# A change to a kernel

A Trainium2 kernel in Tile. Each change is traced through the code before it is run; then its result is given, and at the end why.

## The reference

~~~python
import numpy as np
import jax
import jax.numpy as jnp
def _softmax(x, axis=-1):
    return jax.nn.softmax(x, axis=axis)
def _gelu(x):
    return jax.nn.gelu(x, approximate=True)
def _silu(x):
    return jax.nn.silu(x)
def _sigmoid(x):
    return jax.nn.sigmoid(x)
def _layernorm(x, axis=-1, eps=1e-5):
    m = jnp.mean(x, axis=axis, keepdims=True)
    v = jnp.var(x, axis=axis, keepdims=True)
    return (x - m) / jnp.sqrt(v + eps)
def _scatter_add(tgt, idx, src, axis=0):
    return tgt.at[idx].add(src)
def _segment_sum(src, seg, n):
    return jax.ops.segment_sum(src, seg, n)
kernel_name = 'mk_adj_resnorm_d1_adj_512_30ed13'
def setup_inputs(seed: int = 0):
    np.random.seed(seed)
    _w = jnp.asarray
    def _rec_inputs():
        import jax
        import jax.numpy as jnp
        _gk = jax.random.key(seed)
        x = -0.0002928 + 1 * jax.random.normal(jax.random.fold_in(_gk, 1), (4096, 512), jnp.float32)
        _w = (1.0 + jnp.arange(4096, dtype=jnp.float32)) ** -0.5
        _w = _w / _w.mean()
        _pij = jnp.clip(0.00390625 * _w[:, None] * _w[None, :], 0.0, 1.0)
        _a = jax.random.uniform(jax.random.fold_in(_gk, 2), (4096, 4096)) < _pij
        _a = jnp.logical_or(_a, jnp.eye(4096, dtype=bool))
        _af = _a.astype(jnp.float32)
        _af = _af * jax.random.uniform(jax.random.fold_in(_gk, 3), (4096, 4096), jnp.float32, 0.05, 1e+09)
        adj = _af
        return x, adj
    x, adj = _rec_inputs()
    def _L0_gnn_setup():
        import jax, jax.numpy as jnp
        import numpy as np
        N_HEADS = 4
        N_HIDDEN = 512
        SLOPE = 0.01
        NEG = -1000000000.0
        key = jax.random.key(seed)
        k1, k2, k3, k4 = jax.random.split(key, 4)
        N, F_IN = (8192, 512)
        h = jax.random.normal(k1, (N, F_IN), dtype=jnp.float32)
        W = jax.random.normal(k2, (F_IN, N_HIDDEN * N_HEADS), dtype=jnp.float32) * 0.05
        a = jax.random.normal(k3, (N_HEADS, 2 * N_HIDDEN, 1), dtype=jnp.float32) * 0.05
        adj_mat = jnp.where(jax.random.uniform(k4, (N, N)) < 0.01, 0.0, NEG).astype(jnp.float32)
        return {'h': h, 'adj_mat': adj_mat, 'W': W, 'a': a}
    _L0_gnn_all = _L0_gnn_setup()
    _L0_gnn_in = {k: v for k, v in _L0_gnn_all.items() if k in ('W', 'a', )}
    del _L0_gnn_all
    return {
        "x": x,
        "adj": adj,
        "L0_gnn_W": _L0_gnn_in["W"],
        "L0_gnn_a": _L0_gnn_in["a"],
    }
def reference(x, adj, L0_gnn_W, L0_gnn_a):
    import jax
    import jax.numpy as jnp
    def _L0_gnn_ref(h, adj_mat, W, a):
        import jax, jax.numpy as jnp
        import numpy as np
        N_HEADS = 4
        N_HIDDEN = 512
        SLOPE = 0.01
        NEG = -1000000000.0
        N = h.shape[0]
        ht = (h @ W).reshape(N, N_HEADS, N_HIDDEN).transpose(1, 0, 2)
        a_src = a[:, :N_HIDDEN, 0]
        a_dst = a[:, N_HIDDEN:, 0]
        src = jnp.einsum('hnd,hd->hn', ht, a_src)
        dst = jnp.einsum('hnd,hd->hn', ht, a_dst)
        e = jax.nn.leaky_relu(src[:, :, None] + dst[:, None, :], SLOPE) + adj_mat[None]
        att = jax.nn.softmax(e, axis=-1)
        h_prime = jnp.einsum('hij,hjd->hid', att, ht)
        return h_prime.mean(axis=0)
    x = _layernorm(x + _L0_gnn_ref(x, adj, L0_gnn_W, L0_gnn_a), axis=-1)
    return x
~~~

## The kernel

This version passes the check below.

~~~python
from contextlib import ExitStack
import concourse.bass as bass
import concourse.tile as tile
from concourse import mybir
from concourse.bass import ds, ts
from concourse.masks import make_identity
from concourse._compat import with_exitstack
F32 = mybir.dt.float32
BF16 = mybir.dt.bfloat16
U32 = mybir.dt.uint32
I32 = mybir.dt.int32
AF = mybir.ActivationFunctionType
OP = mybir.AluOpType
AX = mybir.AxisListType
SLOPE = 0.01
EPS = 1e-5
LOWEST = -3.4028234663852886e38
HINTED = tuple(getattr(mybir.EngineType, name) for name in ("PE", "Activation", "DVE", "Pool"))
P = 128
C = 512
E = 32
E_EARLY = 16
E_LAST = 64
EARLY = 18
LAST = 4
SKIP = 8192
TABLED = range(1, 21)
@with_exitstack
def gat_resnorm_kernel(
    ctx: ExitStack,
    tc: tile.TileContext,
    x: bass.AP,
    adj: bass.AP,
    W: bass.AP,
    a: bass.AP,
    out: bass.AP,
):
    nc = tc.nc
    N, D = x.shape
    H = a.shape[0]
    KB = D // P
    NB = N // P
    ctx.enter_context(tc.manual_schedule())
    keep = ctx.enter_context(tc.tile_pool(name="keep", bufs=1))
    ident = keep.tile([P, P], F32, name="ident")
    n_bad = keep.tile([1, NB], I32, name="n_bad")
    any_bad = keep.tile([1, 1], I32, name="any_bad")
    leading_rows(tc, x, adj, W, a, out, ident, n_bad, any_bad)
    flag = nc.values_load(any_bad[0:1, 0:1], min_val=0, max_val=N)
    with tc.If(flag > 0, preferred_fallthrough_block=True, label="general"):
        general(tc, x, adj, W, a, out, ident, n_bad)
@with_exitstack
def leading_rows(ctx, tc, x, adj, W, a, out, ident, n_bad, any_bad):
    nc = tc.nc
    N, D = x.shape
    H = a.shape[0]
    KB, NB = D // P, N // P
    RB = NB - 1
    AHEAD = 5
    Q = 4
    PIECES = 4
    LATE = NB - Q
    BEHIND = LATE - Q
    landing = ctx.enter_context(tc.tile_pool(name="landing", bufs=1))
    landing.tile([P, 56], F32, name="pad")
    hold = landing.tile([P, NB, D], F32, name="hold")
    a_rows = landing.tile([2 * H, D], F32, name="a_rows")
    adj_pool = ctx.enter_context(tc.tile_pool(name="adj_pool", bufs=AHEAD + 1))
    y_pool = ctx.enter_context(tc.tile_pool(name="y_pool", bufs=6))
    lead_pool = ctx.enter_context(tc.tile_pool(name="lead_pool", bufs=1))
    LEADS = (8, 8, LAST)
    once = ctx.enter_context(tc.tile_pool(name="once", bufs=1))
    small = ctx.enter_context(tc.tile_pool(name="small", bufs=5))
    rows = ctx.enter_context(tc.tile_pool(name="rows", bufs=2))
    psum = ctx.enter_context(tc.tile_pool(name="psum", bufs=5, space=bass.MemoryType.PSUM))
    adj_rows = adj[P:, :].rearrange("(p nb) m -> nb p m", nb=RB)
    spans = ((E_EARLY, 0, EARLY), (E, EARLY, NB - LAST), (E_LAST, NB - LAST, NB))
    adj_segs = {e: adj.rearrange("n (s e) -> (n s) e", e=e) for e, _, _ in spans}
    x_rows = x[P:, :].rearrange("(p nb) d -> p nb d", nb=RB)
    out_rows = out[P:, :].rearrange("(p nb) d -> p nb d", nb=RB)
    w_blocks = W.rearrange("(p kb) (h d) -> p (kb h) d", p=P, h=H)
    w_at = NB - KB * H
    w_sum = once.tile([P, KB, D], F32, name="w_sum")
    adj_t = {}
    def pieces(ib):
        return PIECES if ib == NB - 1 else 2 if ib >= LATE else 1
    def load_adj(ib):
        if 0 <= ib < NB:
            t = adj_t[ib] = adj_pool.tile([P, N], F32, name="adj_t")
            n = pieces(ib)
            for k in range(n):
                rows_of = adj_rows[ib - 1] if ib else adj[:P, :]
                nc.sync.dma_start(t[:, ts(k, N // n)], rows_of[:, ts(k, N // n)])
    def load_x(lo, n):
        if lo == 0:
            nc.sync.dma_start(hold[:, 0, :], x[:P, :])
            lo, n = 1, n - 1
        if n:
            nc.sync.dma_start(hold[:, ds(lo, n), :], x_rows[:, ds(lo - 1, n), :])
    def load_w(kb, n):
        nc.sync.dma_start(hold[:, ds(w_at + kb * H, n * H), :], w_blocks[:, ds(kb * H, n * H), :])
    load_adj(0)
    for s in range(2):
        for h in range(0, H, H // 2):
            nc.scalar.dma_start(
                a_rows[ds(s * H + h, H // 2), :], a[ds(h, H // 2), ts(s, D), :].rearrange("h d o -> h (d o)")
            )
    for kb in range(0, KB, 2):
        load_w(kb, 2)
        load_adj(kb // 2 + 1)
    load_x(0, 1)
    for ib in range(KB // 2 + 1, AHEAD):
        load_adj(ib)
    load_x(1, Q - 1)
    make_identity(nc, ident)
    first = once.tile([P, NB], U32, name="first")
    for e, lo, hi in spans:
        if lo == 0:
            nc.gpsimd.iota(first[:, 0:1], pattern=[[0, 1]], base=0, channel_multiplier=N // e)
            lo = 1
        nc.gpsimd.iota(
            first[:, lo:hi], pattern=[[N // e, hi - lo]], base=(P + lo - 1) * N // e,
            channel_multiplier=RB * N // e,
        )
    ones = once.tile([P, P], F32, name="ones")
    nc.gpsimd.memset(ones, 1.0)
    width = once.tile([P, len(spans)], U32, name="width")
    for k, (e, _, _) in enumerate(spans):
        nc.gpsimd.iota(width[:, k : k + 1], pattern=[[0, 1]], base=e, channel_multiplier=0)
    power = once.tile([P, 4], F32, name="power")
    nc.gpsimd.memset(power, -0.5)
    eps = once.tile([P, 1], F32, name="eps")
    nc.gpsimd.memset(eps, EPS)
    zero = once.tile([P, 1], F32, name="zero")
    nc.gpsimd.memset(zero, 0.0)
    nth = once.tile([P, 1], I32, name="nth")
    nc.gpsimd.iota(nth, pattern=[[0, 1]], base=-1, channel_multiplier=-1)
    minus = once.tile([P, 1], F32, name="minus")
    nc.gpsimd.tensor_copy(minus, nth)
    ident_b = once.tile([P, P], BF16, name="ident_b")
    nc.gpsimd.tensor_copy(ident_b, ident)
    minus_b = once.tile([P, P], BF16, name="minus_b")
    nc.gpsimd.tensor_scalar(minus_b, ident, -1.0, None, op0=OP.mult)
    top = once.tile([P, NB, 8], F32, name="top")
    inner = once.tile([P, NB, 8], F32, name="inner")
    xx = once.tile([P, NB], F32, name="xx")
    nm = once.tile([P, NB], F32, name="nm")
    sd = once.tile([P, NB], F32, name="sd")
    lead_by = once.tile([P, 1], F32, name="lead_by")
    def span_of(ib):
        return next(k for k, (_, lo, hi) in enumerate(spans) if lo <= ib < hi)
    seg_of, at_of, lead_of, y_t, yt_of, o_ps = {}, {}, {}, {}, {}, {}
    low_of, pick_of = {}, {}
    def segment_maxima(ib, lo, hi):
        e = spans[span_of(ib)][0]
        if lo == 0:
            seg_of[ib] = small.tile([P, N // e], F32, name=f"seg{e}", bufs=2)
        n = max(pieces(ib), 1 if ib in WHOLE else 2)
        for k in range(lo * n // PIECES, hi * n // PIECES):
            nc.vector.tensor_reduce(
                seg_of[ib][:, ts(k, N // e // n)],
                adj_t[ib][:, ts(k, N // n)].rearrange("p (s e) -> p s e", e=e), axis=AX.X, op=OP.max,
            )
    def find_segment(ib):
        seg = seg_of.pop(ib)
        nc.vector.max(out=top[:, ib, :], in_=seg)
        at = at_of[ib] = small.tile([P, 8], U32, name="at")
        nc.vector.max_index(at, top[:, ib, :], seg)
        if ib < NB - 1:
            fetch_segment(ib)
    def fetch_segment(ib):
        at = at_of.pop(ib)
        row = small.tile([P, 1], U32, name="row")
        nc.gpsimd.tensor_tensor(row, at[:, 0:1], first[:, ib : ib + 1], op=OP.add)
        k = span_of(ib)
        e = spans[k][0]
        lead = lead_pool.tile([P, e], F32, name=f"lead{e}", bufs=LEADS[k])
        nc.gpsimd.indirect_dma_start(
            out=lead, out_offset=None, in_=adj_segs[e],
            in_offset=bass.IndirectOffsetOnAxis(ap=row[:, :1], axis=0),
        )
        lead_of[ib] = lead
        if ib < NB - 1:
            start = at_of[ib] = small.tile([P, 1], U32, name="start")
            if ib in TABLED:
                away = small.tile([P, 1], F32, name="away")
                nc.gpsimd.tensor_scalar(away, at[:, 0:1], float(P // e), float(SKIP), op0=OP.is_lt, op1=OP.mult)
                nc.gpsimd.tensor_scalar(start, at[:, 0:1], float(e), away, op0=OP.mult, op1=OP.add)
            else:
                nc.gpsimd.tensor_tensor(start, at[:, 0:1], width[:, k : k + 1], op=OP.mult)
    def clear_rows(ib):
        y = y_t[ib] = y_pool.tile([P, D], F32, name="y")
        nc.scalar.copy(y, zero.to_broadcast([P, D]))
    def gather_rows(ib, col):
        if ib not in TABLED:
            y = y_t[ib] = y_pool.tile([P, D], F32, name="y")
            nc.gpsimd.indirect_dma_start(
                out=y, out_offset=None, in_=x,
                in_offset=bass.IndirectOffsetOnAxis(ap=col[:, :1], axis=0),
            )
            return
        nc.gpsimd.indirect_dma_start(
            out=y_t[ib], out_offset=None, in_=x,
            in_offset=bass.IndirectOffsetOnAxis(ap=col[:, :1], axis=0),
            bounds_check=N - 1, oob_is_err=False,
        )
        low = low_of[ib] = small.tile([P, 1], BF16, name="low")
        nc.gpsimd.tensor_scalar(low, col, float(SKIP - 1), float(SKIP - 1), op0=OP.max, op1=OP.subtract)
    def find_inner(ib):
        nc.vector.max(out=inner[:, ib, :], in_=lead_of[ib])
    def find_column(ib):
        if ib < BEHIND:
            find_inner(ib)
        within = small.tile([P, 8], U32, name="within")
        nc.vector.max_index(within, top[:, ib, :], lead_of[ib])
        col = small.tile([P, 1], U32, name="col")
        nc.gpsimd.tensor_tensor(col, at_of.pop(ib), within[:, 0:1], op=OP.add)
        gather_rows(ib, col)
    def find_column_in_row(ib):
        col = small.tile([P, 8], U32, name="col")
        nc.vector.max_index(col, top[:, ib, :], adj_t[ib])
        gather_rows(ib, col)
    def turned_rows(y):
        tp = psum.tile([P, KB, P], F32, name="tp", bufs=2)
        for kb in range(KB):
            nc.tensor.transpose(tp[:, kb, :], y[:, ds(kb, P, KB)], ident)
        yt = rows.tile([P, KB, P], F32, name="yt")
        nc.scalar.copy(yt, tp)
        return yt
    def turn(ib):
        yt_of[ib] = turned_rows(y_t.pop(ib))
    def residual(ib):
        start = ib not in o_ps
        if start:
            o_ps[ib] = psum.tile([P, D], F32, name="o")
        nc.tensor.matmul(o_ps[ib], ident, hold[:, ib, :], start=start, stop=False)
    def products(ib, lo=0, hi=KB):
        start = ib not in o_ps
        if start:
            o_ps[ib] = psum.tile([P, D], F32, name="o")
        for kb in range(lo, hi):
            nc.tensor.matmul(
                o_ps[ib], yt_of[ib][:, kb, :], w_sum[:, kb, :],
                start=(start and kb == 0), stop=(kb == KB - 1),
            )
    z = [once.tile([P, D], BF16, name=f"z{k}") for k in range(3)]
    of_table = {}
    def fill_table():
        yt = turned_rows(hold[:, 0, :])
        o = psum.tile([P, D], F32, name="o")
        for kb in range(KB):
            nc.tensor.matmul(o, yt[:, kb, :], w_sum[:, kb, :], start=(kb == 0), stop=(kb == KB - 1))
        whole = of_table[0] = rows.tile([P, D], F32, name="sq")
        nc.scalar.copy(whole, o)
        nc.scalar.copy(z[0], o)
    def split_table():
        for k in range(1, 3):
            o = psum.tile([P, D], F32, name="o")
            nc.tensor.matmul(o, ident, of_table[0], start=True, stop=False)
            for part in range(k):
                nc.tensor.matmul(o, minus_b, z[part], start=False, stop=(part == k - 1))
            nc.scalar.copy(z[k], o)
    def spread(ib):
        where = psum.tile([P, P], F32, name="px", bufs=1)
        nc.tensor.matmul(where, low_of.pop(ib).to_broadcast([P, P]), ident_b, start=True, stop=True)
        off = rows.tile([P, P], F32, name="off")
        nc.scalar.activation(off, where, AF.Square, bias=minus)
        pick = pick_of[ib] = rows.tile([P, P], BF16, name="pick")
        nc.scalar.activation(pick, off, AF.Relu, bias=1.0, scale=-1.0)
    def from_table(ib):
        start = ib not in o_ps
        if start:
            o_ps[ib] = psum.tile([P, D], F32, name="o")
        pick = pick_of.pop(ib)
        for k in range(3):
            nc.tensor.matmul(o_ps[ib], pick, z[k], start=(start and k == 0), stop=False)
    def row_norm(ib):
        sq = rows.tile([P, D], F32, name="sq")
        nc.scalar.activation(sq, hold[:, ib, :], AF.Square, accum_out=xx[:, ib : ib + 1])
    def put_by(ib):
        if ib == BEHIND:
            o_ps["by"] = adj_pool.tile([P, N // D, D], F32, name="adj_t")
        nc.scalar.copy(o_ps["by"][:, ib - BEHIND, :], o_ps.pop(ib))
    def add_x(engine, ib):
        o = o_ps[ib] = o_ps["by"][:, ib - BEHIND, :]
        engine.tensor_add(o, o, hold[:, ib, :])
    def stats(ib):
        o, i = o_ps[ib], slice(ib, ib + 1)
        sq = rows.tile([P, D], F32, name="sq")
        nc.scalar.activation(sq, o, AF.Identity, scale=-1.0 / D, accum_out=nm[:, i])
        sq = rows.tile([P, D], F32, name="sq")
        nc.scalar.activation(sq, o, AF.Square, bias=nm[:, i], accum_out=sd[:, i])
    def parked_stats(ib):
        o, i = o_ps.pop(ib), slice(ib, ib + 1)
        nc.scalar.activation(hold[:, ib, :], o, AF.Identity, scale=-1.0 / D, accum_out=nm[:, i])
        sq = rows.tile([P, D], F32, name="sq")
        nc.scalar.activation(sq, hold[:, ib, :], AF.Square, bias=nm[:, i], scale=-float(D), accum_out=sd[:, i])
    def root(i):
        nc.scalar.activation(sd[:, i], sd[:, i], AF.Sqrt, bias=eps, scale=1.0 / D)
    def rstd(i):
        nc.vector.reciprocal(sd[:, i], sd[:, i])
        nc.gpsimd.tensor_mul(nm[:, i], nm[:, i], sd[:, i])
        nc.gpsimd.tensor_scalar(sd[:, i], sd[:, i], -float(D), None, op0=OP.mult)
    def late_factors(i):
        nc.gpsimd.tensor_scalar(sd[:, i], sd[:, i], 1.0 / D, EPS, op0=OP.mult, op1=OP.add)
        nc.gpsimd.tensor_tensor(sd[:, i], sd[:, i], power[:, : i.stop - i.start], op=OP.pow)
        nc.gpsimd.tensor_mul(nm[:, i], nm[:, i], sd[:, i])
    def finish(ib):
        i = slice(ib, ib + 1)
        o = hold[:, ib, :] if ib < BEHIND else o_ps.pop(ib)
        nc.scalar.activation(hold[:, ib, :], o, AF.Identity, bias=nm[:, i], scale=sd[:, i])
    def residual_in_halves(ib):
        o_ps[ib] = [psum.tile([P, D // 2], F32, name="o") for _ in range(2)]
        for k, o in enumerate(o_ps[ib]):
            nc.tensor.matmul(o, ident, hold[:, ib, ts(k, D // 2)], start=True, stop=False)
    def products_of_half(ib, k):
        for kb in range(KB):
            nc.tensor.matmul(
                o_ps[ib][k], yt_of[ib][:, kb, :], w_sum[:, kb, ts(k, D // 2)],
                start=False, stop=(kb == KB - 1),
            )
    mean_var, rt = {}, {}
    def moments(ib):
        if ib < NB - 1:
            st = small.tile([P, nc.vector.BN_STATS_DIM], F32, name="st", bufs=2)
            nc.vector.bn_stats(st, o_ps[ib])
        else:
            st = halves_st
        mv = mean_var[ib] = small.tile([P, nc.vector.BN_AGGR_DIM], F32, name="mv", bufs=3)
        nc.vector.bn_aggr(mv, st)
        r = rt[ib] = sd[:, ib : ib + 1]
        nc.scalar.activation(r, mv[:, 1:2], AF.Sqrt, bias=eps)
    def factor(ib, shift=False):
        nc.vector.reciprocal(rt[ib], rt[ib])
        if shift:
            nc.vector.scalar_tensor_tensor(
                nm[:, ib : ib + 1], mean_var[ib][:, 0:1], -1.0, rt[ib], op0=OP.mult, op1=OP.mult
            )
    def normalise(ib, o, columns=slice(0, D)):
        nc.vector.tensor_scalar(
            hold[:, ib, columns], o, mean_var[ib][:, 0:1], rt[ib], op0=OP.subtract, op1=OP.mult
        )
    halves_st = once.tile([P, 2, nc.vector.BN_STATS_DIM], F32, name="halves_st")
    def stats_of_half(ib, k):
        nc.vector.bn_stats(halves_st[:, k, :], o_ps[ib][k])
    def finish_in_halves(ib):
        halves, i = o_ps.pop(ib), slice(ib, ib + 1)
        normalise(ib, halves[0], slice(0, D // 2))
        nc.scalar.activation(hold[:, ib, D // 2 :], halves[1], AF.Identity, bias=nm[:, i], scale=sd[:, i])
    def store(queue, lo, n):
        if lo == 0:
            queue.dma_start(out[:P, :], hold[:, 0, :])
            lo, n = 1, n - 1
        queue.dma_start(out_rows[:, ds(lo - 1, n), :], hold[:, ds(lo, n), :])
    def mean_of_heads(kb):
        o = psum.tile([P, D], F32, name="o")
        for h in range(H):
            nc.tensor.matmul(o, ident, hold[:, w_at + kb * H + h, :], start=(h == 0), stop=(h == H - 1))
        nc.scalar.activation(w_sum[:, kb, :], o, AF.Copy, scale=1.0 / H)
    vn = once.tile([P, 1], F32, name="vn")
    ww = once.tile([P, KB * H], F32, name="ww")
    aa = once.tile([2 * H, 1], F32, name="aa")
    def square_sum_of_w(k):
        sq = rows.tile([P, D], F32, name="sq")
        nc.scalar.activation(sq, hold[:, w_at + k, :], AF.Square, accum_out=ww[:, k : k + 1])
    def square_sums_of_a():
        sq = rows.tile([P, D], F32, name="sq")
        nc.scalar.activation(sq[: 2 * H, :], a_rows, AF.Square, accum_out=aa)
    n2 = once.tile([P, 2 * H], F32, name="n2")
    of_norms = {}
    def head_norms(part):
        if part == 0:
            each = once.tile([2 * H, 2 * H], F32, name="each")
            nc.vector.tensor_scalar_mul(each, ident[: 2 * H, : 2 * H], aa)
            pw = of_norms[0] = psum.tile([P, KB * H + 2 * H], F32, name="px", bufs=1)
            nc.tensor.matmul(pw[:, : KB * H], ones, ww, start=True, stop=True)
            nc.tensor.matmul(pw[:, KB * H :], ones[: 2 * H, :], each, start=True, stop=True)
        elif part == 1:
            pw = of_norms[0]
            w2 = once.tile([P, H], F32, name="w2")
            nc.vector.tensor_reduce(
                w2, pw[:, : KB * H].rearrange("p (k h) -> p h k", h=H), axis=AX.X, op=OP.add
            )
            for s in range(2):
                nc.vector.tensor_mul(n2[:, ts(s, H)], pw[:, ds(KB * H + s * H, H)], w2)
            nc.scalar.activation(n2, n2, AF.Sqrt)
        else:
            both = once.tile([P, H], F32, name="both")
            nc.vector.tensor_add(both, n2[:, :H], n2[:, H:])
            nc.vector.tensor_reduce(vn, both, axis=AX.X, op=OP.max)
    xg = once.tile([1, 1], F32, name="xg")
    of_bound = {}
    def bound(part):
        if part == 0:
            xm = once.tile([P, 1], F32, name="xm")
            nc.vector.tensor_reduce(xm, xx, axis=AX.X, op=OP.max)
            px = of_bound[0] = psum.tile([1, P], F32, name="px", bufs=1)
            nc.tensor.transpose(px, xm, ident)
        elif part == 1:
            nc.vector.tensor_reduce(xg, of_bound[0], axis=AX.X, op=OP.max)
        elif part == 2:
            pb = of_bound[2] = psum.tile([P, 1], F32, name="px", bufs=1)
            nc.tensor.matmul(pb, ones[0:1, :], xg, start=True, stop=True)
        else:
            nc.vector.tensor_mul(lead_by, of_bound[2], vn)
            nc.vector.tensor_scalar(lead_by, lead_by, 1.05, 110.0, op0=OP.mult, op1=OP.add)
    gap = once.tile([P, NB], F32, name="gap")
    def test():
        a1 = top[:, :, 0]
        nc.vector.tensor_tensor(gap, top[:, :, 1], inner[:, :, 1], op=OP.max)
        size = once.tile([P, NB], F32, name="size")
        nc.vector.scalar_tensor_tensor(size, a1, -1.0, a1, op0=OP.mult, op1=OP.max)
        nc.vector.tensor_sub(gap, a1, gap)
        nc.vector.tensor_scalar(size, size, -(2.0 ** -22), lead_by, op0=OP.mult, op1=OP.subtract)
        nc.vector.scalar_tensor_tensor(gap, gap, 0.9999, size, op0=OP.mult, op1=OP.add)
        nc.vector.tensor_scalar(gap, gap, 0.0, None, op0=OP.is_gt)
    def count():
        pg = psum.tile([1, NB], F32, name="px", bufs=1)
        nc.tensor.matmul(pg, ones[:, 0:1], gap, start=True, stop=True)
        return pg
    def report(pg):
        nc.vector.tensor_scalar(n_bad, pg, -1.0, float(P), op0=OP.mult, op1=OP.add)
        total = once.tile([1, 1], F32, name="total")
        nc.vector.tensor_reduce(total, pg, axis=AX.X, op=OP.add)
        nc.vector.tensor_scalar(any_bad, total, -1.0, float(N), op0=OP.mult, op1=OP.add)
    x_at = {lo - 1 - lo // (5 * Q): (lo, Q) for lo in range(Q, BEHIND, Q)}
    squares = list(range(KB * H))
    squares_at = {t: 2 if t < 7 else 1 for t in range(3, 15)}
    COLUMN, PROJECT, STATS, BEHIND_ROOT = 2, 3, 4, 3
    FACTORS = (*((lo, lo + Q) for lo in range(0, BEHIND - Q, Q)), (BEHIND - 4, BEHIND - 2), (BEHIND - 2, BEHIND))
    FINISHED = {t: (t - 11,) for t in range(11, 28)}
    FINISHED |= {28: (17, 18), 29: (19, 20), 30: (21,), 31: (22,)}
    WHOLE = range(12, 20)
    END = (*range(1, 3), *range(5, 20))
    for t in range(NB):
        if t == NB // 2:
            tc.mark_branch_hint_location("general", engines=HINTED)
        if t in x_at:
            load_x(*x_at[t])
        if t + AHEAD == NB - 1:
            load_x(LATE, Q)
        load_adj(t + AHEAD)
        middle = PIECES if t in END else 1 if t == NB - 1 else 2
        segment_maxima(t, 0, middle)
        if t >= COLUMN and t not in END and t != COLUMN + 1:
            find_column(t - COLUMN)
        if t not in END:
            segment_maxima(t, middle, PIECES)
        if t == NB - 1:
            for ib in (BEHIND, BEHIND + 2):
                load_x(ib, 2)
        find_segment(t)
        if t in END:
            find_column(t - 1 if t <= COLUMN else t - COLUMN)
        if t + 1 in TABLED:
            clear_rows(t + 1)
        for lo, hi in FACTORS:
            if t == hi - 1 + STATS + BEHIND_ROOT:
                rstd(slice(lo, hi))
        if t < 2:
            mean_of_heads(t)
        elif t == 2:
            mean_of_heads(2)
            mean_of_heads(3)
            fill_table()
        if t == 0:
            square_sums_of_a()
        if 21 <= t < 24:
            head_norms(t - 21)
        ib = t - PROJECT
        if t == NB - 1:
            for late in range(LATE, NB):
                row_norm(late)
        if t == NB - 2:
            residual(LATE)
            residual(LATE + 1)
        if ib >= 0:
            if ib in TABLED:
                spread(ib)
            turn(ib)
            if ib > BEHIND:
                products(ib - 1, KB - 1, KB)
            if ib < BEHIND:
                residual(ib)
            if ib in TABLED:
                from_table(ib)
            products(ib, 0, KB if ib < BEHIND else KB - 1)
            if ib == 0:
                split_table()
        for _ in range(squares_at.get(t, 0)):
            square_sum_of_w(squares.pop(0))
        if t >= BEHIND + STATS:
            put_by(t - STATS)
        elif t >= STATS:
            row_norm(t - STATS)
            parked_stats(t - STATS)
        for lo, hi in FACTORS:
            if t == hi - 1 + STATS:
                root(slice(lo, hi))
        for done in FINISHED.get(t, ()):
            finish(done)
    finish(BEHIND - 1)
    for ib in range(BEHIND, LATE):
        row_norm(ib)
    nc.scalar.activation(xx, xx, AF.Sqrt)
    for ib in range(0, 2 * Q, Q):
        store(nc.sync, ib, Q)
    for ib in range(2 * Q, 4 * Q, 2):
        store(nc.sync, ib, 2)
    for ib in range(4 * Q, BEHIND, Q):
        store(nc.sync, ib, Q)
    add_x(nc.gpsimd, BEHIND)
    find_column(NB - 2)
    fetch_segment(NB - 1)
    add_x(nc.gpsimd, BEHIND + 1)
    find_column_in_row(NB - 1)
    add_x(nc.gpsimd, BEHIND + 2)
    products(LATE, KB - 1, KB)
    turn(NB - 3)
    residual_in_halves(NB - 1)
    products(NB - 3, 0, 1)
    stats(BEHIND)
    bound(0)
    moments(LATE)
    bound(1)
    products(NB - 3, 1, KB - 1)
    bound(2)
    stats(BEHIND + 1)
    factor(LATE)
    normalise(LATE, o_ps.pop(LATE))
    for ib in range(BEHIND, NB):
        find_inner(ib)
    bound(3)
    test()
    turn(NB - 2)
    stats(BEHIND + 2)
    late_factors(slice(BEHIND, BEHIND + 3))
    products(NB - 3, KB - 1, KB)
    pg = count()
    products(NB - 2, 0, KB - 1)
    report(pg)
    moments(NB - 3)
    factor(NB - 3)
    normalise(NB - 3, o_ps.pop(NB - 3))
    turn(NB - 1)
    products(NB - 2, KB - 1, KB)
    add_x(nc.vector, LATE - 1)
    finish(BEHIND)
    finish(BEHIND + 1)
    moments(LATE - 1)
    finish(BEHIND + 2)
    products_of_half(NB - 1, 0)
    products_of_half(NB - 1, 1)
    nc.vector.tensor_add(hold[:, NB - 2, :], o_ps[NB - 2], hold[:, NB - 2, :])
    o_ps[NB - 2] = hold[:, NB - 2, :]
    moments(NB - 2)
    factor(LATE - 1, shift=True)
    finish(LATE - 1)
    stats_of_half(NB - 1, 0)
    factor(NB - 2)
    normalise(NB - 2, o_ps.pop(NB - 2))
    stats_of_half(NB - 1, 1)
    moments(NB - 1)
    factor(NB - 1, shift=True)
    finish_in_halves(NB - 1)
    for ib, n in ((LATE, 2), (BEHIND, 2), (BEHIND + 2, 2), (NB - 2, 1)):
        store(nc.sync, ib, n)
    store(nc.sync, NB - 1, 1)
@with_exitstack
def general(ctx, tc, x, adj, W, a, out, ident, n_bad):
    nc = tc.nc
    N, D = x.shape
    KB, NB, NCH, Q = D // P, N // P, N // C, C // P
    RB = NB - 1
    H = a.shape[0]
    const = ctx.enter_context(tc.tile_pool(name="const", bufs=1))
    x_sb = const.tile([P, NB, D], F32, name="x_sb")
    dst_b = const.tile([P, H, N], F32, name="dst_b")
    src = const.tile([P, NB, H], F32, name="src")
    w_sb = const.tile([P, KB, H * D], F32, name="w_sb")
    x_blocks = x.rearrange("(nb p) d -> p nb d", p=P)
    w_blocks = W.rearrange("(kb p) m -> p kb m", p=P)
    with ExitStack() as pre:
        alone = pre.enter_context(tc.tile_pool(name="all", bufs=1))
        sd_all = alone.tile([2 * H, N], F32, name="sd_all")
        v = alone.tile([P, KB, 2 * H], F32, name="v")
        a_rows = alone.tile([2 * H, D], F32, name="a_rows_g")
        at_d = alone.tile([P, KB, 2 * H], F32, name="at_d")
        two = pre.enter_context(tc.tile_pool(name="two", bufs=2))
        pps = pre.enter_context(tc.tile_pool(name="pps", bufs=2, space=bass.MemoryType.PSUM))
        for g in range(0, NB, 2):
            nc.gpsimd.dma_start(x_sb[:, ds(g, 2), :], x_blocks[:, ds(g, 2), :])
        for kb in range(KB):
            nc.gpsimd.dma_start(w_sb[:, kb, :], w_blocks[:, kb, :])
        for s in range(2):
            nc.gpsimd.dma_start(a_rows[ts(s, H), :], a[:, ts(s, D), :].rearrange("h d o -> h (d o)"))
        ps = pps.tile([P, KB, P], F32, name="ps_x")
        for k in range(KB):
            nc.tensor.transpose(ps[:, k, : 2 * H], a_rows[:, ts(k, P)], ident[: 2 * H, : 2 * H])
        nc.scalar.copy(at_d, ps[:, :, : 2 * H])
        for kb in range(KB):
            for h in range(H):
                ps = pps.tile([P, KB, P], F32, name="ps_x")
                for k in range(KB):
                    nc.tensor.transpose(ps[:, k, :], w_sb[:, kb, ds(h * D + k * P, P)], ident)
                wt = two.tile([P, KB, P], F32, name="wt")
                nc.scalar.copy(wt, ps)
                pv = pps.tile([P, 2], F32, name="ps_s")
                for k in range(KB):
                    nc.tensor.matmul(
                        pv, wt[:, k, :], at_d[:, k, h : 2 * H : H], start=(k == 0), stop=(k == KB - 1)
                    )
                nc.vector.tensor_copy(v[:, kb, h : 2 * H : H], pv)
        for g in range(NCH):
            xT = two.tile([P, KB, C], F32, name="xT")
            for q in range(Q):
                ps = pps.tile([P, KB, P], F32, name="ps_x")
                for kb in range(KB):
                    nc.tensor.transpose(ps[:, kb, :], x_sb[:, g * Q + q, ts(kb, P)], ident)
                nc.scalar.copy(xT[:, :, ts(q, P)], ps)
            ps = pps.tile([2 * H, C], F32, name="ps_sd")
            for kb in range(KB):
                nc.tensor.matmul(ps, v[:, kb, :], xT[:, kb, :], start=(kb == 0), stop=(kb == KB - 1))
            sd = sd_all[:, ts(g, C)]
            nc.vector.tensor_copy(sd, ps)
            for h in range(H):
                pb = pps.tile([P, C], F32, name="ps_b")
                one_hot = ident[: 2 * H, H + h : H + h + 1].to_broadcast([2 * H, P])
                nc.tensor.matmul(pb, one_hot, sd, start=True, stop=True)
                nc.vector.tensor_copy(dst_b[:, h, ts(g, C)], pb)
        for ib in range(NB):
            pt = pps.tile([P, 2 * H], F32, name="ps_s")
            rows_of = sd_all[:, ds(P + ib - 1, P, RB)] if ib else sd_all[:, :P]
            nc.tensor.transpose(pt, rows_of, ident[: 2 * H, : 2 * H])
            nc.vector.tensor_copy(src[:, ib, :], pt[:, :H])
    score = ctx.enter_context(tc.tile_pool(name="score", bufs=1))
    turned = ctx.enter_context(tc.tile_pool(name="turned", bufs=2))
    stat = ctx.enter_context(tc.tile_pool(name="stat", bufs=2))
    psum = ctx.enter_context(tc.tile_pool(name="psum_g", bufs=2, space=bass.MemoryType.PSUM))
    def block(src_of, adj_of, x_of, out_of):
        src_i = stat.tile([P, H], F32, name="src_i", bufs=1)
        nc.vector.tensor_copy(src_i, src_of.rearrange("p o h -> p (o h)"))
        held = psum.tile([P, D], F32, name="o_ps", bufs=1)
        adj_t = score.tile([P, N], F32, name="adj_g")
        nc.gpsimd.dma_start(adj_t, adj_of)
        for h in range(H):
            s = score.tile([P, N], F32, name="s")
            nc.scalar.activation(s, dst_b[:, h, :], AF.Identity, bias=src_i[:, h : h + 1])
            nc.vector.scalar_tensor_tensor(s, s, SLOPE, s, op0=OP.mult, op1=OP.max)
            m = stat.tile([P, 1], F32, name="m")
            nc.vector.tensor_tensor_reduce(
                out=s, in0=s, in1=adj_t, scale=1.0, scalar=LOWEST, op0=OP.add, op1=OP.max, accum_out=m
            )
            nc.vector.tensor_scalar_mul(m, m, -1.0)
            z = stat.tile([P, 1], F32, name="z")
            nc.scalar.activation(s, s, AF.Exp, bias=m, accum_out=z)
            y_ps = psum.tile([P, D], F32, name="y_ps")
            for c in range(NCH):
                ps = psum.tile([P, Q, P], F32, name="pt_ps")
                for q in range(Q):
                    nc.tensor.transpose(ps[:, q, :], s[:, ds(c * C + q * P, P)], ident)
                pt = turned.tile([P, Q, P], F32, name="pt")
                (nc.scalar.copy if c % 2 else nc.vector.tensor_copy)(pt, ps)
                for q in range(Q):
                    nc.tensor.matmul(
                        y_ps, pt[:, q, :], x_sb[:, c * Q + q, :],
                        start=(c == 0 and q == 0), stop=(c == NCH - 1 and q == Q - 1),
                    )
            nc.vector.tensor_scalar_mul(z, z, float(H))
            nc.vector.reciprocal(z, z)
            y = turned.tile([P, D], F32, name="y_g")
            nc.vector.tensor_scalar_mul(y, y_ps, z)
            ps = psum.tile([P, Q, P], F32, name="pt_ps")
            for q in range(Q):
                nc.tensor.transpose(ps[:, q, :], y[:, ts(q, P)], ident)
            yt = turned.tile([P, KB, P], F32, name="pt")
            nc.scalar.copy(yt, ps)
            for kb in range(KB):
                nc.tensor.matmul(
                    held, yt[:, kb, :], w_sb[:, kb, ts(h, D)],
                    start=(h == 0 and kb == 0), stop=(h == H - 1 and kb == KB - 1),
                )
        r = turned.tile([P, D], F32, name="y_g")
        nc.gpsimd.dma_start(r, x_of)
        nc.vector.tensor_add(r, r, held)
        st = stat.tile([P, nc.vector.BN_STATS_DIM], F32, name="st_g")
        nc.vector.bn_stats(st, r)
        mv = stat.tile([P, nc.vector.BN_AGGR_DIM], F32, name="mv_g")
        nc.vector.bn_aggr(mv, st)
        sd = stat.tile([P, 1], F32, name="sd_g")
        nc.vector.tensor_scalar_add(sd, mv[:, 1:2], EPS)
        nc.scalar.activation(sd, sd, AF.Sqrt)
        nc.vector.reciprocal(sd, sd)
        nc.vector.tensor_scalar(r, r, mv[:, 0:1], sd, op0=OP.subtract, op1=OP.mult)
        nc.gpsimd.dma_start(out_of, r)
    here = nc.values_load(n_bad[0:1, 0:1], min_val=0, max_val=P)
    with tc.If(here > 0):
        block(src[:, 0:1, :], adj[:P, :], x[:P, :], out[:P, :])
    with tc.For_i(0, RB, 1) as ib:
        of_block = stat.tile([1, 1], I32, name="of_block", bufs=1)
        nc.vector.tensor_copy(of_block, n_bad[:, 1:][0:1, ds(ib, 1)])
        here = nc.values_load(of_block[0:1, 0:1], min_val=0, max_val=P)
        with tc.If(here > 0):
            rows_of = ds(ib, P, RB)
            block(src[:, 1:, :][:, ds(ib, 1), :], adj[P:, :][rows_of, :], x[P:, :][rows_of, :], out[P:, :][rows_of, :])
_INS = ['x', 'adj', 'L0_gnn_W', 'L0_gnn_a']
_OUTS = [((4096, 512), 'float32')]
def kernel(**inputs):
    import numpy as _np
    import concourse.bacc as _bacc
    import concourse.tile as _tile
    from concourse import mybir as _mybir
    from concourse.bass_utils import run_bass_kernel_spmd as _run
    nc = _bacc.Bacc("TRN2", target_bir_lowering=False, num_devices=1)
    arrays, args = {}, []
    for name in _INS:
        a = _np.ascontiguousarray(inputs[name])
        arrays[f"in_{name}_dram"] = a
        args.append(nc.dram_tensor(f"in_{name}_dram", a.shape, _mybir.dt.from_np(a.dtype), kind="ExternalInput").ap())
    for i, (shape, dtype) in enumerate(_OUTS):
        dt = _mybir.dt.from_np(_np.dtype(dtype))
        args.append(nc.dram_tensor(f"out_{i}_dram", shape, dt, kind="ExternalOutput").ap())
    with _tile.TileContext(nc) as tc:
        gat_resnorm_kernel(tc, *args)
    r = _run(nc, [arrays], core_ids=[0])
    got = tuple(r.results[0][f"out_{i}_dram"] for i in range(len(_OUTS)))
    return got[0]
~~~

## The check

Each version is built for the chip and then run in the instruction-level simulator with its race detector on. The run must end, and the outputs must be finite and agree with the reference within bounds. A version can fail by a data race, a semaphore race, a deadlock, NaN or inf, wrong values, a read of memory that it has not written, or a refusal by the build. The simulator fills memory that was never written with NaN and refuses most reads of bytes that still belong to an earlier tile. Tile gives a tile its slot at its first write; tiles of one tag take their slots in the order in which the code first writes them, while other ready work may be reordered; a deadlock over slots is found when the kernel is built. The race detector takes semaphore waits and drains, with what follows from them, as order. Queue order serves between TensorE's matmuls and transposes, except in the row-tile case below; on another engine it does not order a compute instruction's write after an earlier compute instruction's read, whatever the distance. It also counts as data races, when nothing orders them, two engines on one PSUM bank and 32-partition quadrant, reads included; two matmuls from different row tiles of one tiling mode into one bank and quadrant; and two Pool instructions in which different Q7 cores both read or both write the same 16 partitions, the cores being counted from each operand's start partition. A wait on an engine's compute instruction covers its earlier compute instructions. Most reads of SBUF or PSUM bytes last written under another tensor's name are refused, padding included.

## Change 1, to the kernel above

~~~diff
--- before.py
+++ after.py
@@ -281,9 +281,12 @@
         if ib == BEHIND:
             o_ps["by"] = adj_pool.tile([P, N // D, D], F32, name="adj_t")
         nc.scalar.copy(o_ps["by"][:, ib - BEHIND, :], o_ps.pop(ib))
-    def add_x(engine, ib):
+    def add_x(ib):
         o = o_ps[ib] = o_ps["by"][:, ib - BEHIND, :]
-        engine.tensor_add(o, o, hold[:, ib, :])
+        nc.gpsimd.tensor_add(o, o, hold[:, ib, :])
+    def add_sums(ib):
+        nc.vector.tensor_add(hold[:, ib, :], o_ps[ib], hold[:, ib, :])
+        o_ps[ib] = hold[:, ib, :]
     def stats(ib):
         o, i = o_ps[ib], slice(ib, ib + 1)
         sq = rows.tile([P, D], F32, name="sq")
@@ -297,8 +300,7 @@
         nc.scalar.activation(sq, hold[:, ib, :], AF.Square, bias=nm[:, i], scale=-float(D), accum_out=sd[:, i])
     def root(i):
         nc.scalar.activation(sd[:, i], sd[:, i], AF.Sqrt, bias=eps, scale=1.0 / D)
-    def rstd(i):
-        nc.vector.reciprocal(sd[:, i], sd[:, i])
+    def scales(i):
         nc.gpsimd.tensor_mul(nm[:, i], nm[:, i], sd[:, i])
         nc.gpsimd.tensor_scalar(sd[:, i], sd[:, i], -float(D), None, op0=OP.mult)
     def late_factors(i):
@@ -426,10 +428,12 @@
     x_at = {lo - 1 - lo // (5 * Q): (lo, Q) for lo in range(Q, BEHIND, Q)}
     squares = list(range(KB * H))
     squares_at = {t: 2 if t < 7 else 1 for t in range(3, 15)}
-    COLUMN, PROJECT, STATS, BEHIND_ROOT = 2, 3, 4, 3
+    COLUMN, PROJECT, STATS = 2, 3, 4
     FACTORS = (*((lo, lo + Q) for lo in range(0, BEHIND - Q, Q)), (BEHIND - 4, BEHIND - 2), (BEHIND - 2, BEHIND))
     FINISHED = {t: (t - 11,) for t in range(11, 28)}
-    FINISHED |= {28: (17, 18), 29: (19, 20), 30: (21,), 31: (22,)}
+    FINISHED |= {28: (17, 18), 29: (19, 20)}
+    def lag_of(hi):
+        return hi - 1 + STATS + (3 if hi < BEHIND - 2 else 2)
     WHOLE = range(12, 20)
     END = (*range(1, 3), *range(5, 20))
     for t in range(NB):
@@ -438,16 +442,18 @@
         if t in x_at:
             load_x(*x_at[t])
         if t + AHEAD == NB - 1:
-            load_x(LATE, Q)
+            load_x(LATE, 2)
         load_adj(t + AHEAD)
         middle = PIECES if t in END else 1 if t == NB - 1 else 2
         segment_maxima(t, 0, middle)
         if t >= COLUMN and t not in END and t != COLUMN + 1:
             find_column(t - COLUMN)
+            if t == lag_of(BEHIND) + 1:
+                scales(slice(BEHIND - 2, BEHIND))
         if t not in END:
             segment_maxima(t, middle, PIECES)
         if t == NB - 1:
-            for ib in (BEHIND, BEHIND + 2):
+            for ib in (BEHIND, LATE + 2, BEHIND + 2):
                 load_x(ib, 2)
         find_segment(t)
         if t in END:
@@ -455,8 +461,10 @@
         if t + 1 in TABLED:
             clear_rows(t + 1)
         for lo, hi in FACTORS:
-            if t == hi - 1 + STATS + BEHIND_ROOT:
-                rstd(slice(lo, hi))
+            if t == lag_of(hi):
+                nc.vector.reciprocal(sd[:, lo:hi], sd[:, lo:hi])
+                if hi < BEHIND:
+                    scales(slice(lo, hi))
         if t < 2:
             mean_of_heads(t)
         elif t == 2:
@@ -468,11 +476,13 @@
         if 21 <= t < 24:
             head_norms(t - 21)
         ib = t - PROJECT
+        if t == NB - 2:
+            finish(BEHIND - 3)
+            finish(BEHIND - 2)
         if t == NB - 1:
-            for late in range(LATE, NB):
-                row_norm(late)
-        if t == NB - 2:
-            residual(LATE)
+            row_norm(LATE)
+            row_norm(LATE + 1)
+            finish(BEHIND - 1)
             residual(LATE + 1)
         if ib >= 0:
             if ib in TABLED:
@@ -499,9 +509,9 @@
                 root(slice(lo, hi))
         for done in FINISHED.get(t, ()):
             finish(done)
-    finish(BEHIND - 1)
-    for ib in range(BEHIND, LATE):
+    for ib in (BEHIND, LATE + 2, BEHIND + 2):
         row_norm(ib)
+        row_norm(ib + 1)
     nc.scalar.activation(xx, xx, AF.Sqrt)
     for ib in range(0, 2 * Q, Q):
         store(nc.sync, ib, Q)
@@ -509,18 +519,20 @@
         store(nc.sync, ib, 2)
     for ib in range(4 * Q, BEHIND, Q):
         store(nc.sync, ib, Q)
-    add_x(nc.gpsimd, BEHIND)
     find_column(NB - 2)
+    add_x(BEHIND)
     fetch_segment(NB - 1)
-    add_x(nc.gpsimd, BEHIND + 1)
     find_column_in_row(NB - 1)
-    add_x(nc.gpsimd, BEHIND + 2)
+    for ib in range(BEHIND + 1, LATE):
+        add_x(ib)
+    late_factors(slice(BEHIND, BEHIND + 2))
     products(LATE, KB - 1, KB)
     turn(NB - 3)
     residual_in_halves(NB - 1)
     products(NB - 3, 0, 1)
     stats(BEHIND)
     bound(0)
+    add_sums(LATE)
     moments(LATE)
     bound(1)
     products(NB - 3, 1, KB - 1)
@@ -534,28 +546,26 @@
     test()
     turn(NB - 2)
     stats(BEHIND + 2)
-    late_factors(slice(BEHIND, BEHIND + 3))
+    late_factors(slice(BEHIND + 2, BEHIND + 3))
     products(NB - 3, KB - 1, KB)
     pg = count()
     products(NB - 2, 0, KB - 1)
     report(pg)
+    finish(BEHIND)
     moments(NB - 3)
     factor(NB - 3)
     normalise(NB - 3, o_ps.pop(NB - 3))
+    finish(BEHIND + 1)
     turn(NB - 1)
     products(NB - 2, KB - 1, KB)
-    add_x(nc.vector, LATE - 1)
-    finish(BEHIND)
-    finish(BEHIND + 1)
     moments(LATE - 1)
     finish(BEHIND + 2)
     products_of_half(NB - 1, 0)
     products_of_half(NB - 1, 1)
-    nc.vector.tensor_add(hold[:, NB - 2, :], o_ps[NB - 2], hold[:, NB - 2, :])
-    o_ps[NB - 2] = hold[:, NB - 2, :]
-    moments(NB - 2)
+    add_sums(NB - 2)
     factor(LATE - 1, shift=True)
     finish(LATE - 1)
+    moments(NB - 2)
     stats_of_half(NB - 1, 0)
     factor(NB - 2)
     normalise(NB - 2, o_ps.pop(NB - 2))
~~~

### Trace

1. The diff in order, with N=4096, D=512, P=128, NB=32, KB=H=4, Q=4, LATE=28, BEHIND=24.
   - `add_x` always uses gpsimd. New `add_sums` adds PSUM `o_ps[ib]` to `hold[:, ib, :]` on vector and rebinds `o_ps[ib]`.
   - `rstd` becomes `scales`, with the reciprocal taken out.
   - `BEHIND_ROOT` becomes `lag_of`; `FINISHED` loses entries 30 and 31.
   - `load_x(LATE, Q)` becomes `load_x(LATE, 2)`; blocks 30 and 31 load at t=31.
   - `scales(22:24)` moves behind `find_column`; the reciprocal stays in the `FACTORS` loop.
   - `finish(21)`, `finish(22)` go to t=30 and `finish(23)` to t=31. `residual(LATE)` disappears; `residual(LATE+1)` moves to t=31.
   - `row_norm` is reordered over blocks 24 to 31.
   - Tail: gpsimd adds for blocks 25 to 27 in a loop, then `late_factors(24:26)`; later `late_factors(26:27)`; `add_sums` for 28 and 30; finishes moved.

2. Does each finish find its factors? `lag_of(hi)` is hi+6 for hi of 4 to 20, so 10, 14, 18, 22, 26; for hi=22 it is 27, for hi=24 it is 29. Roots run at hi+3: 7, 11, 15, 19, 23, 25, 27. `finish(0)` is at t=11 after 10, `finish(8)` at 19 after 18, `finish(16)` at 27 after 26. `finish(21)` is at 30 after 27. For 22:24 the reciprocal is at t=29 and `scales` at t=30: 30 is not in END (1, 2, 5 to 19) and not 3, so the branch is taken. `finish(22)` follows it in t=30, and `finish(23)` at t=31. Each block 0 to 23 is finished once: 0 to 16, 17 to 20, 21, 22, 23. Every read of `nm` and `sd` there follows its write.

3. Are the loads in place? `hold[:, 28:30]` is loaded at t=26 (26+5=31), long after the W blocks in `hold[16:32]` were last read: `squares_at` spends 4 entries of 2 at t=3 to 6 and 8 of 1 at 7 to 14, 16 in all. Blocks 30 and 31 are loaded at t=31. `row_norm(28)` and `row_norm(29)` read after the t=26 load; the later loop reads 24, 25, 30, 31, 26, 27 after the t=31 loads. With 0 to 23 from the main loop, all 32 columns of `xx` are written before `nc.scalar.activation(xx, xx, AF.Sqrt)`. Closed by that count.

4. Does removing `residual(LATE)` leave block 28 without a start flag? At t=31, ib=28: `products(28, 0, 3)` has `start = ib not in o_ps`, true, so kb=0 carries start=True. `products(LATE, 3, 4)` ends the group. `add_sums(LATE)` then reads one PSUM input and one SBUF input on vector and writes SBUF, which the engine allows. `moments(LATE)` and `normalise` then use `hold[:, 28, :]`. x is added once. `row_norm(28)` has read plain x earlier in program order, so `xx[28]` is not spoilt. Block 29 keeps `residual(LATE+1)`, which starts its group before `products(29, 0, 1)`.

5. PSUM slots of tag "o" (5). At t=31 the tiles in use are 27 (drained by `put_by(27)`), 29 and 28; afterwards the two halves of block 31, then block 30. Live at most: 28, 29, two halves, 30, which is five. The tile of 30 is written in `products(30, 0, 3)`, after 28's last read in `add_sums`. No cycle appears.

6. `add_x` on gpsimd for 25, 26, 27: both operands are SBUF (`o_ps["by"]` lives in `adj_pool`, `hold` in `landing`), so GpSimd's lack of PSUM access does not matter. `by` rows 0 to 3 are written by `put_by(24)` to `put_by(27)` at t=28 to 31, and `hold[24:28]` is loaded at t=31. Block 27's `moments(27)` comes later. Closed.

7. `late_factors(slice(BEHIND, BEHIND + 2))`: who writes `sd[:, 24:26]` and `nm[:, 24:26]` before it? The first instruction is `nc.gpsimd.tensor_scalar(sd[:, i], sd[:, i], 1.0 / D, EPS, ...)`, a read of columns 24 and 25.
   - `parked_stats` writes `sd` and `nm` only for t-4 below 24, since `if t >= BEHIND + STATS: put_by(...)` takes t=28 onward.
   - `root`, the reciprocals and `scales` end at column 23.
   - `moments` writes `sd[:, ib]` only for 28, 29, 27, 30, 31, all later.
   - No memset covers `sd` or `nm`.
   - The writers of 24 and 25 are the `accum_out` operands in `stats(BEHIND)` and `stats(BEHIND + 1)`. The first stands after `products(NB - 3, 0, 1)`, the second after `bound(2)`. Both come after the new call.

8. Could the call nevertheless wait for those stats? Dependencies follow the order in which instructions are traced: the read at the new place has no earlier writer of those columns, so no wait on ScalarE is made. Instead `stats(BEHIND)` becomes a later write over the same bytes and is ordered after the read. The tile itself has its slot since `parked_stats(0)`, but bytes of columns 24 and 25 were never written; `once` is opened at the start and no earlier pool has been closed beneath it. The gpsimd op therefore reads never-written bytes, which hold NaN in the simulator.

9. What would follow anyway: `stats(24)` and `stats(25)` then overwrite `nm` with the negative mean and `sd` with the raw sum of squares. `finish(24)` and `finish(25)` would use these unconverted as bias and scale, so 256 rows would also be wrong. Column 26 is sound: `late_factors(26:27)` stands after `stats(BEHIND + 2)`.

10. Remaining places. `add_sums(30)` reads block 30's closed group and plain x before `moments(30)`. `finish(27)` follows `factor(27, shift=True)`. Both hold.

11. Forecast: the first fault met should be the read of `sd[:, 24:26]` before any write, certain on every schedule because the order is in the program itself. NaN in the intermediate and wrong rows 24 and 25 are consequences of it, so a read of unwritten memory is the expected failure.

Verdict before the run: it reads memory that it has not written, or goes out of bounds (chance of passing: 4 in 100).

### Result

The version read memory that it had not written, or went out of bounds.

~~~text
RuntimeError: Attempt to read data for sbuf tensor sd_142 (id: 31) accessed memory that's uninitialized
~~~

## Trying a fix

Step 7 found it: the message's `sd_142` is the tile `sd`, read by the early `late_factors(slice(BEHIND, BEHIND + 2))` in columns 24 and 25. The call must follow `stats(BEHIND + 1)`, the later writer, and precede both finishes; directly behind that writer keeps the split in two.

~~~diff
--- before.py
+++ after.py
@@ -526,5 +526,4 @@
     for ib in range(BEHIND + 1, LATE):
         add_x(ib)
-    late_factors(slice(BEHIND, BEHIND + 2))
     products(LATE, KB - 1, KB)
     turn(NB - 3)
@@ -539,4 +538,5 @@
     bound(2)
     stats(BEHIND + 1)
+    late_factors(slice(BEHIND, BEHIND + 2))
     factor(LATE)
     normalise(LATE, o_ps.pop(LATE))
~~~

Both `stats` calls now write columns 24 and 25 of `nm` and `sd` before Pool reads them, and `finish(BEHIND)` and `finish(BEHIND + 1)` stand later. Pool has all three `add_x` calls and the last gathers ahead of the wait, so no cycle arises; `power` has 4 columns for the 2 needed. No tile is added. What remains is a fault elsewhere in the large reordering, which the first stop would have hidden; the walk finds none. Chance of passing: 90 in 100.

The patched version passed the check.

The pass confirms that the early read was the only fault this check met. The patched version was not run on a chip. The patch cures the fault, keeps the split of the factors and gives up only the early place of the call. By the code, any place after `stats(BEHIND + 1)` and before `finish(BEHIND)` would serve. The forecast's "all three `add_x` calls" is false: there are four, for blocks 24 to 27.

## Why change 1 failed

The deciding rule is that most reads of a tile need a write of the same bytes earlier in the code, since in straight code Tile by itself makes a read wait only for writers traced before it. It comes from the check's terms and from step 8. Before the change, one `late_factors(slice(BEHIND, BEHIND + 3))` stood behind all three `stats` calls.

A chip would be harmed too (not run): `finish` would scale 256 rows by raw sums of squares.

The trace in hindsight. The forecast was right. Step 7 decided it by listing the writers of `sd` and `nm` column by column. Step 8 closed the doubt whether Tile could make the call wait for a writer traced later; the failing run fits that.

The counts of step 2 and the 32 columns of `xx` in step 3 hold when recounted. The wrong rows of step 9 follow from the same misplaced call, and by the code the patched version does not have them. Step 11 calls them "wrong rows 24 and 25"; they are the 256 rows of blocks 24 and 25. Its pass also fits steps 2 to 6 and 10, since it keeps the lines they treat.

To carry over. When a change moves or splits a call that reads a slice of a tile, such as one that rescales statistics in place, list for each column of the slice the instruction that first writes it, and check that this instruction stands earlier in the code than the call.
